# A change to a kernel

A Trainium2 kernel in raw Bass. Each change is traced through the code before it is run; then its result is given, and at the end why.

## The inputs

From the reference program:

~~~python
kernel_name = 'mk_metaformer_d1_conv_nhwc768_r2_ca2980'
~~~

The reference program's inputs, by name, type and shape:

~~~text
x: float32 [1, 48, 48, 384]
L0_conv_qkv_w: float32 [384, 1152]
L0_conv_qkv_b: float32 [1152]
L0_conv_proj_w: float32 [384, 384]
L0_conv_proj_b: float32 [384]
L0_conv_rel_pos_h: float32 [95, 32]
L0_conv_rel_pos_w: float32 [95, 32]
L0_ffn_Wg: float32 [384, 8]
L0_ffn_bg: float32 [8]
L0_ffn_W1: float32 [8, 384, 1536]
L0_ffn_b1: float32 [8, 1536]
L0_ffn_W2: float32 [8, 1536, 384]
L0_ffn_b2: float32 [8, 384]
~~~

## The kernel

This version passes the check below. Parts that the changes do not touch are left out, as marked.

~~~python
from contextlib import ExitStack
import concourse.bass as bass
from concourse import mybir
F32 = mybir.dt.float32
F32R = mybir.dt.float32r
ACT = mybir.ActivationFunctionType
ALU = mybir.AluOpType
AX = mybir.AxisListType
P = 128
SIDE = 48
S = SIDE * SIDE
C = 384
KC = C // P
HEADS = 12
HD = C // HEADS
TILES = S // P
TB = 384
BLOCKS = S // TB
TPB = TB // P
# ... lines 20 to 26 left out
def phase_qkv(nc, x, qkv_w, qkv_b, qkv_b_t, qk_hi_d, qk_lo_d, v_d):
    GT = 6
    LN_STEPS = 7
    with ExitStack() as ctx:
        def sb(name, shape, dt=F32):
            return ctx.enter_context(nc.sbuf_tensor(name, shape, dt))
        def sem(name):
            return ctx.enter_context(nc.semaphore(name))
# ... lines 35 to 47 left out
        ident = sb("ident", [P, P])
# ... lines 49 to 54 left out
        ps_t = ctx.enter_context(nc.psum_tensor("ps_t", [P, KC, 512], F32))
# ... lines 56 to 85 left out
        def _(sp):
# ... lines 87 to 91 left out
            sp.dma_start(b_v[:], qkv_b[2 * C:3 * C].rearrange("(a n) -> a n", a=1).broadcast_to([P, C])).then_inc(bv_in, 16)
            sp.wait_ge(ident_ok, 3)
            for i in range(0, BLOCKS // 2):
                for par in range(2):
# ... lines 96 to 103 left out
                    sp.dma_start(v_dv[:, :, bass.ds(blk * TPB * VW, TPB * VW)],
                                 v_sb[:].bitcast(F32).rearrange("p h t w -> p h (t w)")[:, :, bass.ds(blk * TPB * VW, TPB * VW)]).then_inc(st_out[par], 16)
# ... lines 106 to 108 left out
        def _(pool):
            for par in range(2):
                pool.sem_inc(st_out[par], 48)
            pool.memset(ident[:], 0.0).then_inc(ident_ok, 1)
# ... lines 113 to 117 left out
            pool.tensor_tensor(w_lo[:, :, 2 * C:3 * C], w_raw[:, :, 2 * C:3 * C], w_hi[:, :, 2 * C:3 * C].bitcast(F32),
                               ALU.subtract).then_inc(wv_lo_ok, 1)
        @block.scalar
        def _(act):
# ... lines 122 to 124 left out
            def turned_hi(blk, par):
                act.wait_ge(turned, blk + 1)
                act.copy(xt_hi[par][:], ps_t[:, :, 0:TB]).then_inc(xt_hi_ok, 1)
            def projected(i, par, last=False):
# ... lines 129 to 138 left out
                for t in range(TPB):
                    act.wait_ge(vf_ok, TPB * blk + TPB + t + 1)
# ... lines 141 to 144 left out
            for n in range(3):
# ... lines 146 to 148 left out
                else:
                    act.copy(w_hi[:, :, cols], w_raw[:, :, cols]).then_inc(w_hi_ok, 1)
# ... lines 151 to 159 left out
        def _(dve):
            def row(blk, t):
                return x_sb[:, bass.ds(TPB * blk + t, 1), :].rearrange("p a c -> p (a c)")
            def step(ins, blk, n):
                ins.then_inc(ln_own, 1)
                dve.wait_ge(ln_own, LN_STEPS * blk + n)
            def measured(blk, par):
# ... lines 167 to 173 left out
                dve.tensor_scalar(veps[par][:], mv[par][:, :, 1], LN1_EPS, None, ALU.add).then_inc(ln_step, 1)
# ... lines 175 to 186 left out
            def turned_lo(blk, par):
                dve.wait_ge(xt_hi_ok, blk + 1)
                dve.tensor_tensor(xt_lo[par][:], ps_t[:, :, 0:TB], xt_hi[par][:].bitcast(F32),
                                  ALU.subtract).then_inc(xt_lo_ok, 1)
            def projected(i, par, last=False):
                blk = 2 * i + par
                for m in range(QK_TILES):
# ... lines 194 to 198 left out
                    dve.scalar_tensor_tensor(qk_lo[par][:, m, :], ps_y[:, m % 3, 0:TB], b_qk[:, m:m + 1],
                                             qk_hi[par][:, m, :].bitcast(F32), ALU.add, ALU.subtract).then_inc(lo_ok, 1)
                if not last:
                    turned_lo(blk + 1, 1 - par)
                for t in range(TPB):
                    dve.wait_ge(y_ok, OPB * blk + QK_TILES + t + 1)
                    dve.tensor_tensor(v_f[:, t, :], ps_y[:, t, 0:TB], b_v[:], ALU.add).then_inc(vf_ok, 1)
                for t in range(TPB):
                    dve.wait_ge(hi_ok, OPB * blk + QK_TILES + t + 1)
                    tile = bass.ds(TPB * blk + t, 1)
                    dve.tensor_tensor(v_sb[:, :, tile, HD:2 * HD],
                                      v_f[:, t, :].rearrange("p (h a d) -> p h a d", a=1, d=HD),
                                      v_sb[:, :, tile, 0:HD].bitcast(F32), ALU.subtract).then_inc(lo_ok, 1)
            dve.sem_inc(vf_ok, TPB)
# ... lines 213 to 216 left out
            dve.tensor_scalar(b_qk[:, KC:QK_TILES], b_qk[:, KC:QK_TILES], SCALE, None, ALU.mult).then_inc(b_scaled, 1)
# ... lines 218 to 220 left out
            dve.scalar_tensor_tensor(w_lo[:, :, C:2 * C], w_raw[:, :, C:2 * C], SCALE, w_hi[:, :, C:2 * C].bitcast(F32),
                                     ALU.mult, ALU.subtract).then_inc(w_lo_ok, 1)
# ... lines 223 to 232 left out
        def _(pe):
# ... lines 234 to 240 left out
            def projected(blk, par, last_block=False):
                pe.wait_ge(xt_lo_ok, blk + 1)
                hi, lo = xt_hi[par], xt_lo[par]
                for m in range(QK_TILES):
                    if m < 3:
                        pe.wait_ge(vf_ok, TPB * blk + m + 1)
                    else:
                        pe.wait_ge(lo_ok, OPB * blk + m - 2)
                    cut = slice(m * P, (m + 1) * P)
# ... lines 250 to 256 left out
                for t in range(TPB):
                    pe.wait_ge(lo_ok, OPB * blk + t + 4)
                    cut = slice(t * P, (t + 1) * P)
# ... lines 260 to 284 left out
SPLIT_EARLY = 2
# ... lines 286 to 292 left out
def one_hots(pool, key_hi, key_rest, hot, done):
    made = 0
    half = SIDE // 2
# ... lines 296 to 315 left out
def phase_rel(nc, rel_t, qk_hi_d, qk_lo_d, rel_hi_d, rel_lo_d, room, key_hi, key_rest):
    with ExitStack() as ctx:
        def sb(name, shape, dt=F32):
            return ctx.enter_context(nc.sbuf_tensor(name, shape, dt))
        def sem(name):
            return ctx.enter_context(nc.semaphore(name))
# ... lines 322 to 341 left out
        ps = ctx.enter_context(nc.psum_tensor("ps", [P, RINGS, CPB, WIDE], F32))
# ... lines 343 to 425 left out
        def _(act):
            act.wait_ge(tab_in, 48)
            act.copy(tab_hi[:], tab_raw[:]).then_inc(tab_hi_ok, 1)
            for g in range(0, GROUPS):
                for f in range(FILLS):
# ... lines 431 to 434 left out
                    act.copy(places(out_hi[a], f), results(f)).then_inc(r_hi, 1)
        @block.vector
        def _(dve):
# ... lines 438 to 440 left out
            dve.scalar_tensor_tensor(tab[:], tab_hi[:].bitcast(F32), neg_lo[0:K3, :], tab_raw[:], ALU.mult, ALU.add).then_inc(tab_ok, 1)
            for g in range(0, GROUPS):
                for f in range(FILLS):
                    a = ORDER[f // (FILLS // 2)]
                    dve.wait_ge(r_hi, FILLS * g + f + 1)
                    dve.tensor_tensor(places(out_lo[a], f), results(f), places(out_hi[a], f).bitcast(F32),
                                      ALU.subtract).then_inc(r_lo, 1)
def phase_attention(nc, qk_hi_d, qk_lo_d, rel_hi_d, rel_lo_d, v_d, m_d, o_d, sums_d, rec_d,
                    key_hi0, key_rest0, far, room, x, proj_w, proj_b, x1, stats):
    with ExitStack() as ctx:
        def sb(name, shape, dt=F32):
            return ctx.enter_context(nc.sbuf_tensor(name, shape, dt))
        def sem(name):
            return ctx.enter_context(nc.semaphore(name))
# ... lines 455 to 464 left out
        ident = sb("ident2", [P, P])
# ... lines 466 to 480 left out
        raw = nc.alloc_sbuf_tensor_at("raw_weights", [P, KC * C + C + 2], F32, offset=ROOM_AT + KC * S * 4)
# ... lines 482 to 487 left out
        ps_o = ctx.enter_context(nc.psum_tensor("ps_o", [P, 2, 512], F32))
# ... lines 489 to 530 left out
        TPQ = TILES // QBLOCKS
# ... lines 532 to 546 left out
        def low(engine, n, par, idx):
            r = (2 * par + idx) % RING
            engine.wait_ge(f_ok, n + 3)
            engine.tensor_tensor(p_lo[r][:], p_f[idx % 2], p_hi[r][:].bitcast(F32),
                                 ALU.subtract).then_inc(lo_done(0, idx)[0], 1)
# ... lines 552 to 556 left out
        def _(sp):
            def load_hi(h, par):
# ... lines 559 to 562 left out
                sp.dma_start(query_hi[par][HD:P, :].bitcast(F32), rel_hi_d[bass.ds(h, 1), :, :].rearrange("a r n -> (a r) n")).then_inc(hi_in[par], 16)
            def load_kv(h, par):
# ... lines 565 to 567 left out
                sp.dma_start(val[par][:].bitcast(F32).rearrange("p t w -> p (t w)"), v_d[bass.ds(h, 1), :, :].rearrange("a p n -> (a p) n")).then_inc(kv_in[par], 16)
# ... lines 569 to 580 left out
            def load_max(h, b):
# ... lines 582 to 585 left out
                sp.dma_start(query_rest[b][TOP - 1:TOP, :, :].bitcast(F32),
                             row.rearrange("r (a n) -> r a n", a=1).broadcast_to([1, VARIANTS, QB])).then_inc(rest_in[b], 16)
            def store(h, par, b):
# ... lines 589 to 591 left out
                sp.dma_start(o_d[bass.ds(h * HD, HD), b * QB:(b + 1) * QB], o_t[g][0:HD, :, :].rearrange("r c n -> r (c n)")).then_inc(high_out[g], 16)
# ... lines 593 to 603 left out
            def load_x(g):
                rows = slice(g * TPQ, (g + 1) * TPQ)
                sp.wait_ge(scaled, QBLOCKS * (g + 1))
                sp.dma_start(x1[:, rows, :], x.rearrange("(t p) c -> p t c", p=P)[:, rows, :]).then_inc(x_in[g], 16)
# ... lines 608 to 669 left out
        def _(pool):
            pool.memset(ident[:], 0.0).then_inc(ident_ok, 1)
# ... lines 672 to 675 left out
            def joined(n):
# ... lines 677 to 679 left out
                pool.dma_start(o_d[h * HD:(h + 1) * HD, b * QB:(b + 1) * QB], o_t[g][HD:2 * HD, :, :].rearrange("r c n -> r (c n)"),
                               accum_op=ALU.add).then_inc(low_out[g], 16)
# ... lines 682 to 725 left out
        def _(pe):
            def half(tp, s, c, ps):
# ... lines 728 to 751 left out
            def tail(kind, t):
# ... lines 753 to 759 left out
                if kind == "all":
                    pe.wait_ge(low_ok, t + 1)
                    hi, lo = part_hi[t % len(part_hi)], lows[:, :, t * P:(t + 1) * P]
# ... lines 763 to 765 left out
                else:
                    b, c, cut = t // TPQ, t % TPQ // TPB, slice(t % TPB * P, (t % TPB + 1) * P)
# ... lines 768 to 812 left out
            for s in range(UNITS - SHIFT):
# ... lines 814 to 817 left out
                for b in range(2):
                    if s == TILES * (b + 1) + 3:
# ... lines 820 to 822 left out
                        pe.transpose(ps_o[0:6, b, 0:P], neg_m[b][:], ident[:]).then_inc(turned, 1)
# ... lines 824 to 834 left out
        def _(act):
            def exps(h, par, idx, turn=None):
# ... lines 837 to 841 left out
                if turn is not None:
                    act.copy(neg_mt[turn][:], ps_s[0:6, bank, TB:TB + P]).then_inc(negt_ok, 1)
# ... lines 844 to 846 left out
            def head(h, par, last=False):
                for k in range(UNITS):
                    if k % TILES == TILES - 1:
# ... lines 850 to 852 left out
                        if last:
# ... lines 854 to 859 left out
                            for c in range(2):
                                act.copy(ot_hi[:, c, :], ps_o[0:VW, c, 0:TB]).then_inc(acc_a, 1)
                        else:
# ... lines 863 to 865 left out
                            act.copy(o_t[g][:, 0, :], ps_o[0:VW, 0, 0:TB]).then_inc(acc_a, 1)
# ... lines 867 to 871 left out
            for b in range(2):
                act.wait_ge(turned, b + 1)
                act.copy(neg_mt[b][:], ps_o[0:6, b, 0:P]).then_inc(negt_ok, 1)
# ... lines 875 to 882 left out
        def _(dve):
# ... lines 884 to 896 left out
            def low_weights(n):
                hi, lo, source = ((w_hi, w_lo, raw_w), (own_w_hi, own_w_lo, raw_own))[n]
                dve.wait_ge(w_split, 2)
                dve.tensor_tensor(lo[:], source, hi[:].bitcast(F32), ALU.subtract).then_inc(w_low, 1)
            def scale(n):
# ... lines 902 to 909 left out
                dve.tensor_tensor(room[0:rows, c, cols], room[0:rows, c, cols], share[0:rows, c, cols], ALU.mult).then_inc(scaled, 1)
            def low_part(t):
                dve.wait_ge(part_ok, t + 1)
                piece = room[:, 0:KC, t * P:(t + 1) * P]
                dve.tensor_tensor(lows[:, :, t * P:(t + 1) * P], piece, part_hi[t % len(part_hi)].bitcast(F32), ALU.subtract).then_inc(low_ok, 1)
            def added(kind, t):
                n = number_of[kind, t]
                if kind == "all":
# ... lines 918 to 920 left out
                    dve.tensor_tensor(x1[:, t, :], ps_m[:, n % 2, 0:C], x1[:, t, :], ALU.add).then_inc(evicted, 1)
                else:
# ... lines 923 to 926 left out
                    dve.scalar_tensor_tensor(x1[:, t, :], ps_m[:, n % 2, 0:C], rec[:, t:t + 1], x1[:, t, :], ALU.mult, ALU.add).then_inc(evicted, 1)
# ... lines 928 to 932 left out
            def head(h, par, last=False):
                for k in range(UNITS):
                    if k % TILES == TILES - 1:
# ... lines 936 to 938 left out
                        if last:
                            for c in range(2):
                                dve.wait_ge(acc_a, ACC + 2 * b + c + 1)
                                dve.tensor_tensor(ot_lo[:, c, :], ps_o[0:VW, c, 0:TB], ot_hi[:, c, :].bitcast(F32),
                                                  ALU.subtract).then_inc(acc_d, 1)
                        else:
# ... lines 945 to 947 left out
                            dve.tensor_copy(o_t[g][:, 1, :], ps_o[0:VW, 1, 0:TB]).then_inc(acc_d, 1)
# ... lines 949 to 985 left out
            for idx in range(LOW_LEAD):
                if idx % POOL_EVERY < POOL_EVERY - 1:
                    low(dve, idx, 0, idx)
# ... lines 989 to 992 left out
EXPERTS = 8
TOP_K = 2
FF = 4 * C
CHUNKS = 3
FCH = FF // CHUNKS
FB = FCH // P
PIECE = KC * FCH
# ... lines 1000 to 1006 stand in the diff
RING_AT = 81888
HALF = 4 * CHUNKS * PIECE
# ... lines 1009 to 1012 left out
class Place:
    def __init__(self, nc, at, end):
        self.nc, self.at, self.end = nc, at, end
    def __call__(self, name, shape, dt=F32):
        t = self.nc.alloc_sbuf_tensor_at(name, shape, dt, offset=self.at)
        size = 4
        for n in shape[1:]:
            size *= n
        self.at += -(-size // 32) * 32
        assert self.at <= self.end, (name, self.at, self.end)
        return t
def needs(engine, sem, n):
    if n > 0:
        engine.wait_ge(sem, n)
class Sparse:
    def __init__(self, nc, ctx, w1_u, b1_t, w2_u, b2, out, x1, stats):
        def sem(name):
            return ctx.enter_context(nc.semaphore(name))
        sb = Place(nc, PERSIST_AT, RING_AT)
        self.w1_u, self.b1_t, self.w2_u, self.b2 = w1_u, b1_t, w2_u, b2
        self.out = out[0:S, :]
        self.out_all = out
# ... lines 1035 to 1040 stand in the diff
        self.at_half = sb("at_half", [1, SLOTS], mybir.dt.int32)
        self.at_piece = sb("at_piece", [1, SLOTS], mybir.dt.int32)
        self.at_bias = sb("at_bias", [1, SLOTS], mybir.dt.int32)
        self.ends = sb("ends", [1, EXPERTS], mybir.dt.int32)
        self.free_at = sb.at
        self.stats = stats
        self.ring = nc.alloc_sbuf_tensor_at("w_ring", [P, 2 * HALF], F32R, offset=RING_AT)
        self.x1 = x1
        self.b_in = sem("b_in3")
        self.raw_in = [sem(f"raw_in{i}") for i in range(RAWS)]
        self.split_hi = sem("split_hi")
        self.w_ok = sem("w_ok")
        self.xn_out = [sem(f"xn_out{i}") for i in range(2)]
        self.x1_out = sem("x1_out")
    def load_piece(self, sp, i):
        e, part = i // PIECES, i % PIECES
        src = (self.w1_u, self.w2_u)[part % 2]
        u = e * CHUNKS + part // 2
        sp.dma_start(self.raw[i % RAWS][:], src[u:u + 1, :, :].rearrange("a p n -> (a p) n")).then_inc(self.raw_in[i % RAWS], 16)
    def split_piece(self, engine, i):
        e, part = i // PIECES, i % PIECES
        base = (1 - e % 2) * HALF + part % 2 * (2 * CHUNKS * PIECE) + part // 2 * PIECE
        hi = self.ring[:, base:base + PIECE]
        lo = self.ring[:, base + CHUNKS * PIECE:base + (CHUNKS + 1) * PIECE]
        raw = self.raw[i % RAWS][:]
# ... lines 1066 to 1072 stand in the diff
            return ctx.enter_context(nc.semaphore(name))
        x1, stats, ident = moe.x1, moe.stats, moe.ident
        TK = TOP_K * TILES
        I32 = mybir.dt.int32
        early = Place(nc, ROOM_AT, PERSIST_AT)
        xn = [early(f"xnn{i}", [P, TPB, C]) for i in range(2)]
        xt_hi = [early(f"xtt_hi{i}", [P, KC, TB], F32R) for i in range(2)]
        xt_lo = [early(f"xtt_lo{i}", [P, KC, TB], F32R) for i in range(2)]
# ... lines 1081 to 1097 stand in the diff
        g_raw = sb("g_raw", [P, KC, EXPERTS])
        g_hi = sb("g_hi", [P, KC, EXPERTS], F32R)
        g_lo = sb("g_lo", [P, KC, EXPERTS], F32R)
# ... lines 1101 to 1103 left out
        root = sb("root2", [P, TILES])
        rstd = sb("rstd2", [P, TILES])
        nt = sb("nt2", [P, TILES])
# ... lines 1107 to 1113 stand in the diff
        upto = sb("upto", [P, EXPERTS, TILES])
        count = sb("count", [P, EXPERTS, TILES])
        over = sb("over", [P, EXPERTS, TILES])
# ... lines 1117 to 1120 left out
        own_k = sb("own_k", [P, TOP_K, TILES, EXPERTS])
        prod = sb("prod", [P, TOP_K, TILES, EXPERTS])
        pos = sb("pos", [P, TK])
        tmp = sb("tmp", [P, TK])
        tile_at = sb("tile_at", [P, TK])
        row_at = sb("row_at", [P, TK])
        g_k = sb("g_k", [P, TK])
        gk_hi = sb("gk_hi", [P, TK], F32R)
        gk_lo = sb("gk_lo", [P, TK], F32R)
        token = sb("token", [P, TK])
        each_row = sb("each_row", [P, P])
        each_tile = sb("each_tile", [P, ROWS])
# ... lines 1133 to 1138 left out
        e_s = again("e_s", [P, SLOTS])
        odd_s = again("odd_s", [P, SLOTS])
        found = again("found", [P, 3, ROWS])
        dump = again("dump", [P, SLOTS])
        ps_t = [ctx.enter_context(nc.psum_tensor(f"ps_t{i}", [P, KC, 512], F32)) for i in range(2)]
        ps_g = ctx.enter_context(nc.psum_tensor("ps_g", [P, 2, 512], F32))
        w_in = sem("g_in")
        b2_in = sem("b2_in")
        ident_ok = sem("ident_ok3")
        const_ok = sem("const_ok")
        w_hi_ok = sem("gw_hi_ok")
        w_lo_ok = sem("gw_lo_ok")
        b2_hi_ok = sem("b2_hi_ok")
        b2_lo_ok = sem("b2_lo_ok")
# ... lines 1153 to 1158 left out
        tlo_ok = sem("tlo_ok")
        l_ok = sem("l_ok")
        lt_ok = sem("lt_ok")
# ... lines 1162 to 1182 stand in the diff
            for blk in range(BLOCKS):
                if 2 <= blk < 2 + SPLIT_EARLY:
                    sp.wait_ge(moe.w_ok, blk - 1)
                    moe.load_piece(sp, RAWS + blk - 2)
                sp.wait_ge(xn_ok, blk + 1)
                sp.dma_start(xn_d.rearrange("(t p) c -> p t c", p=P)[:, blk * TPB:(blk + 1) * TPB, :], xn[blk % 2][:]).then_inc(moe.xn_out[blk % 2], 16)
# ... lines 1189 to 1198 stand in the diff
                               pattern=[[-1, P]], channel_multiplier=1).then_inc(ident_ok, 1)
            pool.memset(ones_raw[:], 1.0).then_inc(const_ok, 1)
            pool.memset(same_e[:], 1.0).then_inc(const_ok, 1)
            pool.memset(turn[:], 1.0).then_inc(const_ok, 1)
            pool.iota(many[:], [[P, TILES]], base=0, channel_multiplier=0, allow_small_or_imprecise_dtypes=True).then_inc(const_ok, 1)
            pool.memset(one_e[:], 1.0)
            pool.iota(each_row[:], [[1, P]], base=0, channel_multiplier=0, allow_small_or_imprecise_dtypes=True)
            pool.iota(each_tile[:], [[P, ROWS]], base=0, channel_multiplier=0, allow_small_or_imprecise_dtypes=True)
            pool.iota(each_slot[:], [[1, SLOTS]], base=0, channel_multiplier=0, allow_small_or_imprecise_dtypes=True)
# ... lines 1208 to 1214 stand in the diff
            pool.memset(same_e[:, :, 0:1], 0.0)
# ... lines 1216 to 1228 stand in the diff
                pe.wait_ge(xn_ok, blk + 1)
                for k in range(KC):
                    for t in range(TPB):
                        last = pe.transpose(ps_t[par][:, k, t * P:(t + 1) * P], xn[par][:, t, k * P:(k + 1) * P], ident[:])
                last.then_inc(t_ok, 1)
            pe.wait_ge(ident_ok, 2)
            def step(i, par, last=False):
                blk = 2 * i + par
                pe.wait_ge(tlo_ok, blk + 1)
                if not last:
                    transposed(blk + 2, par)
                pe.wait_ge(lt_ok, blk + 1)
                for n, (w, v) in enumerate([(g_hi, xt_hi), (g_lo, xt_hi), (g_hi, xt_lo)]):
                    for k in range(KC):
                        logits = pe.matmul(ps_g[0:EXPERTS, par, 0:TB], w[:, k, :], v[par][:, k, :],
                                           start=(n + k == 0), stop=(n == 2 and k == KC - 1))
                logits.then_inc(l_ok, 1)
# ... lines 1246 to 1252 left out
                step(BLOCKS // 2 - 1, par, last=True)
            pe.wait_ge(lt_ok, BLOCKS + 2)
            for t in range(TILES):
# ... lines 1256 to 1284 stand in the diff
            act.dma_start(g_b[:], gate_b.rearrange("(n a) -> n a", a=1)).then_inc(w_in, 16)
            act.wait_ge(root_in, 1)
# ... lines 1287 to 1294 stand in the diff
            def logits_out(blk, par):
                act.wait_ge(l_ok, blk + 1)
                act.activation(logit_t[:, bass.ds(blk * TB, TB)], ps_g[0:EXPERTS, par, 0:TB], ACT.Identity,
# ... lines 1298 to 1302 left out
                    logits_out(2 * i + par, par)
                    turned_hi(2 * i + par + 2, par)
            for par in range(2):
# ... lines 1306 to 1319 stand in the diff
            def step(ins):
                n_own[0] += 1
                ins.then_inc(own, 1)
                dve.wait_ge(own, n_own[0])
# ... lines 1324 to 1327 left out
            dve.tensor_scalar(veps[:], mv[:, :, 1], LN2_EPS, None, ALU.add).then_inc(root_in, 1)
            dve.wait_ge(root_ok, 1)
            step(dve.reciprocal(rstd[:], root[:]))
            step(dve.tensor_tensor(nt[:], rstd[:], rstd[:], ALU.mult))
            step(dve.tensor_tensor(nt[:], nt[:], veps[:], ALU.mult))
            step(dve.tensor_scalar(nt[:], nt[:], -0.5, 1.5, ALU.mult, ALU.add))
            step(dve.tensor_tensor(rstd[:], rstd[:], nt[:], ALU.mult))
            def normalised(blk, par):
                for t in range(TPB):
                    tile = bass.ds(TPB * blk + t, 1)
                    last = dve.tensor_scalar(xn[par][:, t, :], x1[:, tile, :].rearrange("p a c -> p (a c)"),
                                             mv[:, tile, 0:1].rearrange("p a c -> p (a c)"), rstd[:, tile],
                                             ALU.subtract, ALU.mult)
                last.then_inc(xn_ok, 1)
            def turned_lo(blk, par):
                dve.wait_ge(thi_ok, blk + 1)
                dve.tensor_tensor(xt_lo[par][:], ps_t[par][:, :, 0:TB], xt_hi[par][:].bitcast(F32),
                                  ALU.subtract).then_inc(tlo_ok, 1)
# ... lines 1346 to 1348 left out
            dve.tensor_tensor(g_lo[:], g_raw[:], g_hi[:].bitcast(F32), ALU.subtract).then_inc(w_lo_ok, 1)
# ... lines 1350 to 1356 left out
            def over_e(v):
                return v.rearrange("p (t a) -> p t a", a=1).broadcast_to(each)
# ... lines 1359 to 1361 left out
            dve.tensor_tensor(gate[:], logits, over_e(top[:]), ALU.subtract).then_inc(e_in, 1)
            dve.wait_ge(e_ok, 1)
            step(dve.tensor_reduce(top[:], gate_e[:], AX.X, ALU.add))
            step(dve.reciprocal(top[:], top[:]))
            step(dve.tensor_tensor(gate[:], gate_e[:], over_e(top[:]), ALU.mult))
            for s in range(EXPERTS):
                for lo_e, hi_e, op in ((0, s + 1, ALU.is_gt), (s + 1, EXPERTS, ALU.is_ge)):
                    if lo_e < hi_e:
                        last = dve.tensor_tensor(beats[:, s, :, lo_e:hi_e],
                                                 gate[:, :, s:s + 1].broadcast_to([P, TILES, hi_e - lo_e]),
                                                 gate[:, :, lo_e:hi_e], op)
# ... lines 1373 to 1379 stand in the diff
            both = [P, TOP_K, TILES, EXPERTS]
            def shared(v):
                return v.rearrange("p (k t) e -> p k t e", k=1).broadcast_to(both)
            step(dve.tensor_tensor(prod[:], own_k[:], shared(gate[:]), ALU.mult))
            step(dve.tensor_reduce(g_k[:], prod[:].rearrange("p k t e -> p (k t) e"), AX.X, ALU.add))
# ... lines 1385 to 1391 stand in the diff
            dve.tensor_tensor(count[:].rearrange("p e t -> p (e t)"), flat, total, ALU.subtract)
            step(dve.tensor_tensor(over[:], upto[:, :, TILES - 1:TILES].broadcast_to([P, EXPERTS, TILES]),
                                   many[:].rearrange("p (a t) -> p a t", a=1).broadcast_to([P, EXPERTS, TILES]), ALU.is_gt))
            dve.tensor_tensor(count[:].rearrange("p e t -> p (e t)"), count[:].rearrange("p e t -> p (e t)"),
                              ps_g[:, 0, 0:EXPERTS * TILES], ALU.add)
            step(dve.tensor_reduce(tiles_e[:], over[:], AX.X, ALU.add))
            step(dve.tensor_tensor_scan(ends_f[:], one_e[:], tiles_e[:], 0.0, ALU.mult, ALU.add))
            dve.tensor_scalar(moe.ends[:], ends_f[0:1, :], float(CHUNKS), float(1 - CHUNKS), ALU.mult, ALU.add)
            step(dve.tensor_tensor(base_e[:], ends_f[:], tiles_e[:], ALU.subtract))
            step(dve.tensor_scalar(base_e[:], base_e[:], float(P), None, ALU.mult))
            step(dve.tensor_tensor(count[:], count[:], base_e[:].rearrange("p (e a) -> p e a", a=1).broadcast_to([P, EXPERTS, TILES]), ALU.add))
            places = count[:].rearrange("p e t -> p t e").rearrange("p (k t) e -> p k t e", k=1).broadcast_to(both)
            step(dve.tensor_tensor(prod[:], own_k[:], places, ALU.mult))
            step(dve.tensor_reduce(pos[:], prod[:].rearrange("p k t e -> p (k t) e"), AX.X, ALU.add))
            step(dve.tensor_scalar(tmp[:], pos[:], -(P / 2 - 0.25), None, ALU.add))
            step(dve.tensor_scalar(tmp[:], tmp[:], MIDDLE, None, ALU.add))
            step(dve.tensor_scalar(tile_at[:], tmp[:], -MIDDLE, None, ALU.add))
            step(dve.tensor_tensor(row_at[:], pos[:], tile_at[:], ALU.subtract))
# ... lines 1410 to 1436 stand in the diff
            step(dve.tensor_copy(found[:].rearrange("p a n -> p (a n)"), ps_t[1][:, 0, 0:3 * ROWS]))
            dve.tensor_tensor(moe.gate_s[:], found[:, 0, 0:SLOTS], found[:, 1, 0:SLOTS], ALU.add)
            dve.tensor_scalar(moe.gidx[:], found[:, 2, 0:SLOTS], -1.0, 0.0, ALU.add, ALU.max)
            step(dve.tensor_scalar(dump[:], found[:, 2, 0:SLOTS], 0.0, spare[:], ALU.is_equal, ALU.mult))
            dve.scalar_tensor_tensor(moe.sidx[:], found[:, 2, 0:SLOTS], -1.0, dump[:], ALU.add, ALU.add)
def phase_experts(nc, xn_d, moe):
# ... lines 1443 to 1445 left out
    with ExitStack() as ctx:
        def sem(name):
            return ctx.enter_context(nc.semaphore(name))
        sb = Place(nc, ROOM_AT, PERSIST_AT)
        x_g = [sb(f"x_g{i}", [P, C]) for i in range(G_RING - 1)]
        x_g.append(Place(nc, moe.free_at, RING_AT)("x_g_last", [P, C]))
        xt_hi = [sb(f"xg_hi{i}", [P, KC, P], F32R) for i in range(2)]
        xt_lo = [sb(f"xg_lo{i}", [P, KC, P], F32R) for i in range(2)]
        xt_f = sb("xg_f", [P, KC, P])
        z_sb = [sb(f"z_sb{i}", [P, FB, P]) for i in range(2)]
        h_f = [sb(f"h_f{i}", [P, FB, P]) for i in range(2)]
# ... lines 1457 to 1462 stand in the diff
        ps_x = ctx.enter_context(nc.psum_tensor("ps_x", [P, 512], F32))
        x_in = [sem(f"xg_in{i}") for i in range(G_RING)]
        x_t = sem("x_t")
# ... lines 1466 to 1470 left out
        hf_ok = sem("hf_ok")
        hhi_ok = sem("hhi_ok")
        hlo_ok = sem("hlo_ok")
# ... lines 1474 to 1484 stand in the diff
            def gather(s):
                needs(pool, x_t, s - G_RING + 1)
                pool.indirect_dma_start(out=x_g[s % G_RING][:], out_offset=None, in_=xn_d[:, :],
                                        in_offset=bass.IndirectOffsetOnAxis(ap=moe.gidx[:, s:s + 1], axis=0),
                                        bounds_check=S - 1, oob_is_err=True).then_inc(x_in[s % G_RING], 16)
            def x_low(s):
                pool.wait_ge(xf_ok, s + 1)
                pool.tensor_tensor(xt_lo[s % 2][:], xt_f[:], xt_hi[s % 2][:].bitcast(F32), ALU.subtract).then_inc(xlo_ok, 1)
            def h_low(u):
                pool.wait_ge(hhi_ok, u + 1)
                pool.tensor_tensor(h_lo[u % H_RING][:], h_f[u % 2][:], h_hi[u % H_RING][:].bitcast(F32), ALU.subtract).then_inc(hlo_ok, 1)
            def scatter(s):
                pool.wait_ge(ye_ok, s + 1)
                needs(pool, sc_out, 16 * s)
                pool.indirect_dma_start(out=moe.out_all[:, :], out_offset=bass.IndirectOffsetOnAxis(ap=moe.sidx[:, s:s + 1], axis=0),
                                        in_=y_sb[s % 2][:], in_offset=None, bounds_check=S + P - 1, oob_is_err=True,
# ... lines 1501 to 1506 stand in the diff
            pool.wait_ge(moe.x1_out, 16 * BLOCKS)
            for u in range(UNITS_F + 2):
# ... lines 1509 to 1519 left out
        def _(pe):
            at_half, at_piece = {}, {}
# ... lines 1522 to 1528 stand in the diff
                for k in range(KC):
                    last = pe.transpose(ps_x[:, k * P:(k + 1) * P], x_g[s % G_RING][:, k * P:(k + 1) * P], moe.ident[:])
                last.then_inc(x_t, 1)
            def up(u):
                s, c = u // CHUNKS, u % CHUNKS
# ... lines 1534 to 1540 stand in the diff
                        cols = bass.ds(at_half[s] + ((part * CHUNKS + c) * PIECE + k * FCH), FCH)
                        last = pe.matmul(ps_z[:, u % 2, :], v[s % 2][:, k, :], moe.ring[:, cols], start=(n == 0), stop=(n == 8))
                        n += 1
                last.then_inc(z_ok, 1)
            def turn_z(u):
                pe.wait_ge(zc_ok, u + 1)
                needs(pe, hf_ok, u - 1)
                for b in range(FB):
                    last = pe.transpose(ps_h[:, u % 2, b, :], z_sb[u % 2][:, b, :], moe.ident[:])
                last.then_inc(t_ok, 1)
            def down(u):
                s, c = u // CHUNKS, u % CHUNKS
# ... lines 1553 to 1559 stand in the diff
                        cols = bass.ds(at_half[s] + ((2 * CHUNKS + part * CHUNKS + c) * PIECE + b * C), C)
# ... lines 1561 to 1569 stand in the diff
                    up(u)
                ahead = u // CHUNKS + 1
                if ahead < SLOTS and u % CHUNKS == 1:
# ... lines 1573 to 1582 left out
        def _(act):
            at_bias = {}
            def x_out(s):
                act.wait_ge(x_t, s + 1)
                needs(act, z_ok, CHUNKS * (s - 1))
                act.copy(xt_hi[s % 2][:].rearrange("p k n -> p (k n)"), ps_x[:, 0:C])
                needs(act, xlo_ok, s)
                act.copy(xt_f[:].rearrange("p k n -> p (k n)"), ps_x[:, 0:C]).then_inc(xf_ok, 1)
            def z_out(u):
                act.wait_ge(z_ok, u + 1)
                needs(act, t_ok, u - 1)
                act.copy(z_sb[u % 2][:].rearrange("p b n -> p (b n)"), ps_z[:, u % 2, :]).then_inc(zc_ok, 1)
            def gelus(u):
                s, c = u // CHUNKS, u % CHUNKS
                if c == 0:
                    at_bias[s] = act.value_load(moe.at_bias[0:1, s:s + 1], min_val=0, max_val=FF // P * (EXPERTS - 1))
# ... lines 1599 to 1604 left out
            def h_high(u):
                act.wait_ge(hf_ok, u + 1)
                needs(act, y_ok, u - H_RING + 1)
                act.copy(h_hi[u % H_RING][:], h_f[u % 2][:]).then_inc(hhi_ok, 1)
            def y_out(s):
                act.wait_ge(y_ok, CHUNKS * s + CHUNKS)
                needs(act, sc_out, 16 * (s - 1))
                act.activation(y_sb[s % 2][:], ps_o[:, s % 2, 0:C], ACT.Copy, scale=moe.gate_s[:, s:s + 1]).then_inc(ye_ok, 1)
# ... lines 1613 to 1637 left out
def program(nc, x, qkv_w, qkv_b, qkv_b_t, proj_w, proj_b, rel_t, gate_w, gate_b, w1_u, b1_t, w2_u, b2, out):
# ... lines 1639 to 1652 left out
    with ExitStack() as ctx:
        room = ctx.enter_context(nc.sbuf_tensor("room", [P, HPT, S], F32))
        x1 = nc.alloc_sbuf_tensor_at("x1", [P, TILES, C], F32, offset=RING_AT)
        stats = nc.alloc_sbuf_tensor_at("x1_stats", [P, TILES, 6], F32, offset=STATS_AT)
        with ExitStack() as keys:
            far = [keys.enter_context(nc.sbuf_tensor("key_hi1", [P, S], F32R)),
                   keys.enter_context(nc.sbuf_tensor("key_rest1", [TOP, S], F32R)),
                   keys.enter_context(nc.sbuf_tensor("query_hi1", [P, S], F32R))]
            keys.enter_context(nc.sbuf_tensor("margin", [P, (RING_AT - PERSIST_AT) // 4 - 3 * S], F32))
# ... lines 1662 to 1666 left out
        moe = Sparse(nc, ctx, w1_u, b1_t, w2_u, b2, out, x1, stats)
# ... lines 1668 to 1696 left out
~~~

## The check

Each version is built for the chip and then run in the instruction-level simulator with its race detector on. The run must end, and the outputs must be finite and agree with the reference within bounds. A version can fail by a data race, a semaphore race, a deadlock, NaN or inf, wrong values, a read of memory that it has not written, or a refusal by the build. The simulator fills memory that was never written with NaN and refuses most reads of bytes that still belong to an earlier tile. The race detector takes semaphore waits and drains, with what follows from them, as order. Queue order serves between TensorE's matmuls and transposes, except in the row-tile case below; on another engine it does not order a compute instruction's write after an earlier compute instruction's read, whatever the distance. It also counts as data races, when nothing orders them, two engines on one PSUM bank and 32-partition quadrant, reads included; two matmuls from different row tiles of one tiling mode into one bank and quadrant; and two Pool instructions in which different Q7 cores both read or both write the same 16 partitions, the cores being counted from each operand's start partition. A wait on an engine's compute instruction covers its earlier compute instructions. Most reads of SBUF or PSUM bytes last written under another tensor's name are refused, padding included.

## Change 1, to the kernel above

~~~diff
--- before.py
+++ after.py
@@ -1000,7 +1000,9 @@
 SLOTS = 43
 ROWS = SLOTS + 1
 PIECES = 2 * CHUNKS
-RAWS = 4
+RAWS = 2
+STEP = C // PIECES
+B2_ROWS = 33
 MIDDLE = 1.5 * 2.0 ** 30
 ROOM_AT = 16512
 PERSIST_AT = ROOM_AT + HPT * S * 4
@@ -1035,6 +1037,7 @@
         self.raw = [sb(f"w_raw{i}_", [P, PIECE]) for i in range(RAWS)]
         self.b1_sb = sb("b1_sb", [P, EXPERTS * FF // P])
         self.ident = sb("ident3", [P, P])
+        self.b2_rows = sb("b2_rows", [B2_ROWS, EXPERTS * C], F32R)
         self.gate_s = sb("gate_s", [P, SLOTS])
         self.gidx = sb("gidx", [P, SLOTS], mybir.dt.int32)
         self.sidx = sb("sidx", [P, SLOTS], mybir.dt.int32)
@@ -1066,7 +1069,7 @@
         engine.wait_ge(self.raw_in[i % RAWS], 16 * (i // RAWS) + 16)
         engine.tensor_copy(hi, raw).then_inc(self.split_hi, 1)
         engine.wait_ge(self.split_hi, i + 1)
-        engine.tensor_tensor(lo, raw, hi.bitcast(F32), ALU.subtract).then_inc(self.w_ok, 1)
+        engine.tensor_tensor(lo, raw, hi.bitcast(F32), ALU.subtract).then_inc(self.w_ok, STEP)
 def phase_gates(nc, gate_w, gate_b, xn_d, moe):
     with ExitStack() as ctx:
         def sem(name):
@@ -1081,17 +1084,13 @@
         logit_t = early("logit_t", [EXPERTS, S])
         late = Place(nc, ROOM_AT, PERSIST_AT)
         is_row = late("is_row", [P, TK, P], F32R)
-        comb_hi = late("comb_hi", [EXPERTS, S], F32R)
-        comb_lo = late("comb_lo", [EXPERTS, S], F32R)
         sb = Place(nc, WORK_AT, FIRST_AT)
+        told_at = sb.at
         told = sb("told", [P, TK, 3, ROWS], F32R)
         beats_at = sb.at
         beats = sb("beats", [P, EXPERTS, TILES, EXPERTS])
         again = Place(nc, beats_at, sb.at)
-        bt = [sb(f"bt{i}", [P, C]) for i in range(2)]
-        b2_raw = sb("b2_raw", [EXPERTS, C])
-        b2_hi = sb("b2_hi", [EXPERTS, C], F32R)
-        b2_lo = sb("b2_lo", [EXPERTS, C], F32R)
+        b2_raw = Place(nc, told_at, beats_at)("b2_raw", [B2_ROWS, EXPERTS * C])
         ones_raw = sb("ones_raw", [P, P])
         before = sb("before", [P, P], F32R)
         ones = sb("ones", [P, P], F32R)
@@ -1107,7 +1106,6 @@
         gate = sb("gate", [P, TILES, EXPERTS])
         gate_e = sb("gate_e", [P, TILES, EXPERTS])
         rank = sb("rank", [P, TILES, EXPERTS])
-        comb = sb("comb", [P, TILES, EXPERTS])
         top = sb("top", [P, TILES])
         sel = sb("sel", [P, EXPERTS, TILES], F32R)
         same_e = sb("same_e", [P, EXPERTS, TILES])
@@ -1162,21 +1160,16 @@
         g_ok = sem("g_ok")
         e_in = sem("e_in")
         e_ok = sem("e_ok")
-        comb_ok = sem("comb_ok")
         sel_ok = sem("sel_ok")
         count_ok = sem("count_ok")
-        ct_ok = sem("ct_ok")
-        chi_ok = sem("chi_ok")
-        clo_ok = sem("clo_ok")
-        b_ok = sem("b_ok")
-        bt_ok = sem("bt_ok")
-        x1_ok = sem("x1_ok3")
         told_ok = sem("told_ok")
         found_ok = sem("found_ok")
         block = ctx.enter_context(nc.Block())
         @block.sync
         def _(sp):
-            sp.dma_start(b2_raw[:], moe.b2).then_inc(b2_in, 16)
+            sp.wait_ge(const_ok, 1)
+            for r in (0, B2_ROWS - 1):
+                sp.dma_start(b2_raw[r:r + 1, :], moe.b2.rearrange("(a e) c -> a (e c)", a=1)).then_inc(b2_in, 16)
             for i in range(RAWS):
                 moe.load_piece(sp, i)
             sp.dma_start(moe.b1_sb[:], moe.b1_t).then_inc(moe.b_in, 16)
@@ -1189,10 +1182,10 @@
             sp.wait_ge(moe.b_in, 16)
             for blk in range(BLOCKS):
                 tiles = slice(blk * TPB, (blk + 1) * TPB)
-                sp.wait_ge(x1_ok, TPB * (blk + 1))
                 sp.dma_start(moe.out.rearrange("(t p) c -> p t c", p=P)[:, tiles, :], x1[:, tiles, :]).then_inc(moe.x1_out, 16)
         @block.gpsimd
         def _(pool):
+            pool.memset(b2_raw[:], 0.0).then_inc(const_ok, 1)
             pool.memset(ident[:], 0.0).then_inc(ident_ok, 1)
             pool.wait_ge(ident_ok, 1)
             pool.affine_select(out=ident[:], in_=ident[:], compare_op=ALU.not_equal, fill=1.0, base=0,
@@ -1208,7 +1201,7 @@
             pool.iota(spare[:], [[0, 1]], base=S + 1, channel_multiplier=1, allow_small_or_imprecise_dtypes=True)
             pool.iota(token[:].rearrange("p (k t) -> p k t", k=TOP_K), [[0, TOP_K], [P, TILES]], base=1, channel_multiplier=1,
                       allow_small_or_imprecise_dtypes=True)
-            pool.wait_ge(const_ok, 4)
+            pool.wait_ge(const_ok, 5)
             pool.affine_select(out=before[:], in_=ones_raw[:], compare_op=ALU.is_gt, fill=0.0, base=0,
                                pattern=[[1, P]], channel_multiplier=-1)
             pool.tensor_copy(ones[:], ones_raw[:])
@@ -1216,13 +1209,11 @@
             for e in range(1, EXPERTS - 1, 2):
                 pool.memset(turn[:, e:e + 1], -1.0)
             pool.memset(many[:, 0:1], -1.0).then_inc(const_ok, 1)
+            pool.wait_ge(const_ok, 6)
             pool.wait_ge(b2_hi_ok, 1)
-            pool.tensor_tensor(b2_lo[:], b2_raw[:], b2_hi[:].bitcast(F32), ALU.subtract).then_inc(b2_lo_ok, 1)
-            for i in range(SPLIT_EARLY):
-                moe.split_piece(pool, i)
-            for t in range(TILES):
-                pool.wait_ge(bt_ok, t + 1)
-                pool.tensor_tensor(x1[:, t, :], x1[:, t, :], bt[t % 2][:], ALU.add).then_inc(x1_ok, 1)
+            low = moe.b2_rows[B2_ROWS - 1:B2_ROWS, :]
+            pool.tensor_tensor(low, b2_raw[B2_ROWS - 1:B2_ROWS, :], low.bitcast(F32), ALU.subtract).then_inc(b2_lo_ok, 1)
+            pool.wait_ge(b2_lo_ok, 1)
         @block.tensor
         def _(pe):
             def transposed(blk, par):
@@ -1256,29 +1247,17 @@
                 last = pe.transpose(ps_g[:, 0, t * EXPERTS:(t + 1) * EXPERTS], logit_t[:, t * P:(t + 1) * P],
                                     ident[0:EXPERTS, 0:EXPERTS])
             last.then_inc(g_ok, 1)
-            pe.wait_ge(const_ok, 5)
+            pe.wait_ge(const_ok, 6)
             pe.wait_ge(sel_ok, 1)
             flat = sel[:].rearrange("p e t -> p (e t)")
             pe.matmul(ps_g[:, 1, 0:EXPERTS * TILES], ones[:], flat, start=True, stop=True)
             pe.matmul(ps_g[:, 0, 0:EXPERTS * TILES], before[:], flat, start=True, stop=True).then_inc(count_ok, 1)
-            pe.wait_ge(comb_ok, 1)
-            for t in range(TILES):
-                last = pe.transpose(ps_t[t // 12][0:EXPERTS, t % 12 // 4, t % 4 * P:(t % 4 + 1) * P], comb[:, t, :], ident[:])
-            last.then_inc(ct_ok, 1)
-            pe.wait_ge(clo_ok, 2)
-            pe.wait_ge(b2_lo_ok, 1)
-            for t in range(TILES):
-                needs(pe, bt_ok, t - 2)
-                cut = slice(t * P, (t + 1) * P)
-                for n, (v, w) in enumerate([(comb_hi, b2_hi), (comb_hi, b2_lo), (comb_lo, b2_hi)]):
-                    last = pe.matmul(ps_t[0][:, t % 3, 0:C], v[:, cut], w[:], start=(n == 0), stop=(n == 2))
-                last.then_inc(b_ok, 1)
-                if t == 5:
-                    pe.wait_ge(told_ok, 1)
-                    for k in range(TK):
-                        last = pe.matmul(ps_t[1][:, 0, 0:3 * ROWS], is_row[:, k, :], told[:, k, :, :].rearrange("p a n -> p (a n)"),
-                                         start=(k == 0), stop=(k == TK - 1))
-                    last.then_inc(found_ok, 1)
+            for half in range(TOP_K):
+                pe.wait_ge(told_ok, half + 1)
+                for k in range(half * TILES, (half + 1) * TILES):
+                    last = pe.matmul(ps_t[1][:, 0, 0:3 * ROWS], is_row[:, k, :], told[:, k, :, :].rearrange("p a n -> p (a n)"),
+                                     start=(k == 0), stop=(k == TK - 1))
+            last.then_inc(found_ok, 1)
         @block.scalar
         def _(act):
             act.dma_start(g_raw[:], gate_w.rearrange("(k p) n -> p k n", p=P)).then_inc(w_in, 16)
@@ -1287,8 +1266,8 @@
             act.activation(root[:], veps[:], ACT.Sqrt).then_inc(root_ok, 1)
             act.wait_ge(w_in, 32)
             act.copy(g_hi[:], g_raw[:]).then_inc(w_hi_ok, 1)
-            act.wait_ge(b2_in, 16)
-            act.copy(b2_hi[:], b2_raw[:]).then_inc(b2_hi_ok, 1)
+            act.wait_ge(b2_in, 32)
+            act.copy(moe.b2_rows[:], b2_raw[:]).then_inc(b2_hi_ok, 1)
             def turned_hi(blk, par):
                 act.wait_ge(t_ok, blk + 1)
                 act.copy(xt_hi[par][:], ps_t[par][:, :, 0:TB]).then_inc(thi_ok, 1)
@@ -1306,14 +1285,6 @@
                 logits_out(BLOCKS - 2 + par, par)
             act.wait_ge(e_in, 1)
             act.activation(gate_e[:], gate[:], ACT.Exp).then_inc(e_ok, 1)
-            act.wait_ge(ct_ok, 1)
-            for i, n in ((0, 12), (1, 6)):
-                view = ps_t[i][0:EXPERTS, :, :].rearrange("e b n -> e (b n)")
-                act.copy(comb_hi[:, 12 * P * i:12 * P * i + n * P], view[:, 0:n * P]).then_inc(chi_ok, 1)
-            for t in range(TILES):
-                act.wait_ge(b_ok, t + 1)
-                needs(act, x1_ok, t - 1)
-                act.copy(bt[t % 2][:], ps_t[0][:, t % 3, 0:C]).then_inc(bt_ok, 1)
         @block.vector
         def _(dve):
             n_own = [0]
@@ -1373,7 +1344,6 @@
             step(last)
             step(dve.tensor_reduce(rank[:].rearrange("p t e -> p (t e)"), beats[:].rearrange("p s t e -> p (t e) s"), AX.X, ALU.add))
             dve.tensor_scalar(sel[:].rearrange("p e t -> p t e"), rank[:], TOP_K - 0.5, None, ALU.is_lt).then_inc(sel_ok, 1)
-            dve.scalar_tensor_tensor(comb[:], rank[:], TOP_K - 0.5, gate[:], ALU.is_lt, ALU.mult).then_inc(comb_ok, 1)
             for k in range(TOP_K):
                 last = dve.tensor_scalar(own_k[:, k, :, :], rank[:], float(k), None, ALU.is_equal)
             step(last)
@@ -1385,7 +1355,7 @@
             step(dve.tensor_copy(gk_hi[:], g_k[:]))
             dve.tensor_tensor(gk_lo[:], g_k[:], gk_hi[:].bitcast(F32), ALU.subtract)
             dve.wait_ge(count_ok, 1)
-            dve.wait_ge(const_ok, 5)
+            dve.wait_ge(const_ok, 6)
             total = ps_g[:, 1, 0:EXPERTS * TILES]
             flat = upto[:].rearrange("p e t -> p (e t)")
             step(dve.tensor_tensor_scan(flat, same_e[:].rearrange("p e t -> p (e t)"), total, 0.0, ALU.mult, ALU.add))
@@ -1410,27 +1380,26 @@
             by_tile = [P, TK, ROWS]
             def along(v, shape):
                 return v.rearrange("p (n a) -> p n a", a=1).broadcast_to(shape)
+            dve.wait_ge(b2_lo_ok, 1)
             step(dve.tensor_tensor(told[:, :, 2, :], along(tile_at[:], by_tile),
                                    each_tile[:].rearrange("p (a n) -> p a n", a=1).broadcast_to(by_tile), ALU.is_equal))
             for par in range(2):
                 dve.wait_ge(moe.xn_out[par], 16 * BLOCKS // 2)
-            dve.tensor_tensor(is_row[:], along(row_at[:], [P, TK, P]),
-                              each_row[:].rearrange("p (a n) -> p a n", a=1).broadcast_to([P, TK, P]), ALU.is_equal)
-            dve.tensor_tensor(told[:, :, 0, :], told[:, :, 2, :].bitcast(F32), along(gk_hi[:].bitcast(F32), by_tile), ALU.mult)
-            step(dve.tensor_tensor(told[:, :, 1, :], told[:, :, 2, :].bitcast(F32), along(gk_lo[:].bitcast(F32), by_tile), ALU.mult))
-            dve.tensor_tensor(told[:, :, 2, :], told[:, :, 2, :].bitcast(F32), along(token[:], by_tile), ALU.mult).then_inc(told_ok, 1)
-            for i, n in ((0, 12), (1, 6)):
-                dve.wait_ge(chi_ok, i + 1)
-                view = ps_t[i][0:EXPERTS, :, :].rearrange("e b n -> e (b n)")
-                cut = slice(12 * P * i, 12 * P * i + n * P)
-                dve.tensor_tensor(comb_lo[:, cut], view[:, 0:n * P], comb_hi[:, cut].bitcast(F32), ALU.subtract).then_inc(clo_ok, 1)
+            for half in range(TOP_K):
+                some = slice(half * TILES, (half + 1) * TILES)
+                rows_of, tiles_of = [P, TILES, P], [P, TILES, ROWS]
+                dve.tensor_tensor(is_row[:, some, :], along(row_at[:, some], rows_of),
+                                  each_row[:].rearrange("p (a n) -> p a n", a=1).broadcast_to(rows_of), ALU.is_equal)
+                dve.tensor_tensor(told[:, some, 0, :], told[:, some, 2, :].bitcast(F32), along(gk_hi[:, some].bitcast(F32), tiles_of), ALU.mult)
+                step(dve.tensor_tensor(told[:, some, 1, :], told[:, some, 2, :].bitcast(F32), along(gk_lo[:, some].bitcast(F32), tiles_of), ALU.mult))
+                dve.tensor_tensor(told[:, some, 2, :], told[:, some, 2, :].bitcast(F32), along(token[:, some], tiles_of), ALU.mult).then_inc(told_ok, 1)
             by_slot = [P, SLOTS, EXPERTS - 1]
             step(dve.tensor_tensor(passed[:], along(each_slot[:], by_slot),
                                    ends_f[:, 0:EXPERTS - 1].rearrange("p (a e) -> p a e", a=1).broadcast_to(by_slot), ALU.is_ge))
             step(dve.tensor_tensor(turned[:], passed[:], turn[:].rearrange("p (a e) -> p a e", a=1).broadcast_to(by_slot), ALU.mult))
             dve.tensor_reduce(e_s[:], passed[:], AX.X, ALU.add)
             step(dve.tensor_reduce(odd_s[:], turned[:], AX.X, ALU.add))
-            dve.tensor_scalar(moe.at_piece[:], e_s[0:1, :], float(PIECES), None, ALU.mult)
+            dve.tensor_scalar(moe.at_piece[:], e_s[0:1, :], float(C), None, ALU.mult)
             dve.tensor_scalar(moe.at_bias[:], e_s[0:1, :], float(FF // P), None, ALU.mult)
             dve.tensor_scalar(moe.at_half[:], odd_s[0:1, :], -float(HALF), float(HALF), ALU.mult, ALU.add)
             dve.wait_ge(found_ok, 1)
@@ -1457,6 +1426,8 @@
         h_hi = [sb(f"h_hi{i}", [P, FB, P], F32R) for i in range(H_RING)]
         h_lo = [sb(f"h_lo{i}", [P, FB, P], F32R) for i in range(H_RING)]
         y_sb = [sb(f"y_sb{i}", [P, C]) for i in range(2)]
+        ones = sb("ones3", [B2_ROWS, P], F32R)
+        ones_f = sb("ones3_f", [B2_ROWS, P])
         ps_z = ctx.enter_context(nc.psum_tensor("ps_z", [P, 2, 512], F32))
         ps_h = ctx.enter_context(nc.psum_tensor("ps_h", [P, 2, FB, P], F32))
         ps_o = ctx.enter_context(nc.psum_tensor("ps_o3", [P, 2, 512], F32))
@@ -1474,11 +1445,12 @@
         y_ok = sem("y_ok4")
         ye_ok = sem("ye_ok")
         sc_out = sem("sc_out")
+        ones_ok = sem("ones_ok")
         block = ctx.enter_context(nc.Block())
         @block.sync
         def _(sp):
             for i in range(RAWS + SPLIT_EARLY, EXPERTS * PIECES):
-                sp.wait_ge(moe.w_ok, i - RAWS + 1)
+                sp.wait_ge(moe.w_ok, STEP * (i - RAWS + 1))
                 moe.load_piece(sp, i)
         @block.gpsimd
         def _(pool):
@@ -1501,6 +1473,10 @@
                                         compute_op=ALU.add).then_inc(sc_out, 16)
             for par in range(2):
                 pool.wait_ge(moe.xn_out[par], 16 * BLOCKS // 2)
+            pool.memset(ones_f[:], 1.0).then_inc(ones_ok, 1)
+            pool.wait_ge(ones_ok, 1)
+            pool.tensor_copy(ones[:], ones_f[:]).then_inc(ones_ok, 1)
+            pool.wait_ge(ones_ok, 2)
             for s in range(G_RING):
                 gather(s)
             x_low(0)
@@ -1522,7 +1498,7 @@
             def load_half(s):
                 at_half[s] = pe.value_load(moe.at_half[0:1, s:s + 1], min_val=0, max_val=HALF)
             def load_piece_count(s):
-                at_piece[s] = pe.value_load(moe.at_piece[0:1, s:s + 1], min_val=0, max_val=PIECES * (EXPERTS - 1))
+                at_piece[s] = pe.value_load(moe.at_piece[0:1, s:s + 1], min_val=0, max_val=C * (EXPERTS - 1))
             def turn_x(s):
                 pe.wait_ge(x_in[s % G_RING], 16 * (s // G_RING) + 16)
                 needs(pe, xf_ok, s)
@@ -1534,7 +1510,7 @@
                 if c == 0:
                     pe.wait_ge(xlo_ok, s + 1)
                 needs(pe, zc_ok, u - 1)
-                pe.wait_ge(moe.w_ok, at_piece[s] + (2 * c + 1))
+                pe.wait_ge(moe.w_ok, at_piece[s] + STEP * (2 * c + 1))
                 n = 0
                 for v, part in ((xt_hi, 0), (xt_lo, 0), (xt_hi, 1)):
                     for k in range(KC):
@@ -1553,7 +1529,7 @@
                 pe.wait_ge(hlo_ok, u + 1)
                 if c == 0:
                     needs(pe, ye_ok, s - 1)
-                pe.wait_ge(moe.w_ok, at_piece[s] + (2 * c + 2))
+                pe.wait_ge(moe.w_ok, at_piece[s] + STEP * (2 * c + 2))
                 n = 0
                 for v, part in ((h_hi, 0), (h_hi, 1), (h_lo, 0)):
                     for b in range(FB):
@@ -1561,9 +1537,12 @@
                         last = pe.matmul(ps_o[:, s % 2, 0:C], v[u % H_RING][:, b, :], moe.ring[:, cols],
                                          start=(c == 0 and n == 0), stop=(c == CHUNKS - 1 and n == 3 * FB - 1))
                         n += 1
+                if c == 0:
+                    last = pe.matmul(ps_o[:, s % 2, 0:C], ones[:], moe.b2_rows[:, bass.ds(at_piece[s], C)], start=False, stop=False)
                 last.then_inc(y_ok, 1)
             load_half(0)
             load_piece_count(0)
+            pe.wait_ge(ones_ok, 2)
             turn_x(0)
             for u in range(UNITS_F + 2):
                 if u < UNITS_F:
~~~

### Trace

1. Hunks in order.
- Constants: RAWS 4→2, STEP = 384/6 = 64, B2_ROWS = 33.
- Sparse: new persistent `b2_rows` [33, 3072] F32R.
- `split_piece`: w_ok rises by STEP.
- phase_gates buffers: `comb*`, `bt`, `b2_hi`, `b2_lo` go; `b2_raw` becomes [33, 3072] at `told_at`.
- Semaphores comb_ok, ct_ok, chi_ok, clo_ok, b_ok, bt_ok, x1_ok go.
- sp: waits const_ok, then two row DMAs of b2; the x1 store loses its x1_ok wait.
- pool: memset of b2_raw first; const_ok counts move up by one; b2 low row computed; the loop of `split_piece` calls and the x1 additions go.
- pe: comb transposes and bias matmuls go; the `found` matmuls run in two halves.
- act: b2_in 32, copy into b2_rows; comb copies and bt copies go.
- dve: comb goes, wait on b2_lo_ok before told, two told halves, at_piece in units of C.
- phase_experts: `ones`, `ones_f`, ones_ok, w_ok waits scaled by STEP, bias matmul into ps_o.

2. Persistent space. With HPT = 4, PERSIST_AT = 16512 + 4·2304·4 = 53376, RING_AT − PERSIST_AT = 28512 and `margin` is 216 floats, which is positive; HPT = 4 fits. PIECE = 3·512 = 1536, so a raw is 6144 bytes. Two raws fewer free 12288 bytes, and b2_rows takes 3072·4 = 12288. The sum is 24576 + 384 + 512 + 6·192 + 32 = 26656 as before, and x_g_last adds 1536: 28192 ≤ 28512.

3. b2_raw space: told is 36·3·44·4 = 19008 bytes, b2_raw is 12288. It fits in its Place. The experts' area grows by 2·512 bytes within 36864. G_RING and H_RING stand in left-out lines; with 4 and 3 the sum would be 35840 + 1024 = 36864, which still meets `self.at <= self.end`. This total rests on unseen constants.

4. b2 chain. Does every read row of b2_raw get written under that name? The pool memset covers all 33 partitions and raises const_ok to 1. sp waits for 1, then writes rows 0 and 32, 16 + 16. act waits b2_in 32, copies all to b2_rows and raises b2_hi_ok. The pool waits b2_hi_ok 1, then subtracts on partition 32 alone, a legal start, SBUF only. The result raises b2_lo_ok; dve waits it before `told` overwrites these bytes. The act read of b2_raw precedes b2_hi_ok, which precedes b2_lo_ok. This chain is ordered.

5. const_ok counts. Increments: memset b2_raw 1, ones_raw, same_e, turn, many → 5, and `many[:, 0:1]` → 6. The pool waits 5 then 6, pe and dve wait 6. The totals agree.

6. The told halves. Half 0 writes is_row[:, 0:18] and told's first 18 tiles, told_ok 1; half 1 gives told_ok 2. pe waits 1 for k = 0..17 and 2 for k = 18..35, with start at k = 0 and stop at k = 35, all into ps_t[1] bank 0. Nothing else writes that bank between. Half 1's slot 2 product reads told[:, some, 2, :], completed by the earlier step. These are consistent.

7. The removed pool loop. The deleted lines are `for i in range(SPLIT_EARLY): moe.split_piece(pool, i)`. SPLIT_EARLY is still 2 and the diff does not touch it. Who waits for those splits? The sp queue of phase_gates keeps:
`if 2 <= blk < 2 + SPLIT_EARLY: sp.wait_ge(moe.w_ok, blk - 1)` and then `moe.load_piece(sp, RAWS + blk - 2)`.
Trips: blk 0 and blk 1 skip the wait and store xn after xn_ok 1 and 2. At blk 2 sp waits for moe.w_ok ≥ 1. w_ok is raised only in `split_piece`, whose first call, for i = 0, was the pool's. The diff adds no call to it.

8. Could a left-out line split piece 0? In the passing version the pool split pieces 0 and 1 with `engine.wait_ge(self.split_hi, i + 1)`, counts 1 and 2. A second split of the same pieces elsewhere would make the split_hi counts wrong and w_ok run ahead of the pieces, and that version passes. So unseen calls can only be for i ≥ 2, as `range(RAWS + SPLIT_EARLY, ...)` in the experts' sp also indicates. For i = 2 the helper needs raw_in[0] ≥ 32, which is the second load into raw[0]. That load is the one blocked behind sp's wait at blk 2. Even without it, the first unseen split would raise split_hi to 1 and wait for 3.

9. Following the stop. sp stands at blk 2 with w_ok 0. It never issues the stores for blk 2 to 5, so moe.xn_out[0] and xn_out[1] stay at 16 each. dve executes `dve.wait_ge(moe.xn_out[par], 16 * BLOCKS // 2)`, that is 48, and cannot pass; pe waits for told_ok, which dve would raise. The Block cannot end, so phase_experts, where the other splits run, is not reached. Does the STEP of 64 help? Only if some split completes; none does. The wait is not conditional, so this holds on every schedule.

10. Remaining places, briefly. The x1 store by sp without x1_ok: x1 is no longer modified in this phase, so only earlier writes matter. `b2_rows` as moving operand: K = 33 partitions in both `ones` and b2_rows, 384 columns within bank s % 2, start=False after the chunk's first matmul, so it adds. Rows 1 to 31 hold zeros. at_piece = 384·e serves both as column and as 6·e pieces times 64, with max 2688 as declared. `ones` is written by the pool and pe waits ones_ok 2. `last` then raises y_ok on the bias matmul, still once for each unit.

11. Weighing. The bias arithmetic, the aliasing of b2_raw with told, and the counts hold. The deleted splits of pieces 0 and 1 leave sp waiting on w_ok with no producer in this phase, and that is met on every schedule. A build refusal would need a tighter experts' area than the likely exact fit, and no race shows ahead of it. The forecast is a hang in phase_gates at sp's block 2.

Verdict before the run: it deadlocks (chance of passing: 4 in 100).

### Result

The version deadlocked.

~~~text
DeadlockException: Deadlock detected!
simulate(): machine quiescent with 60 timeline(s) still parked — deadlock:
  core 0 I-20179: parked on SemWait { wait: SyncWait { sync_type: semaphore, id: 198, ant_name: Some("w_ok"), wait_mode: sem_ge_imm, wait_value: Some(1), wait_reg: None }, receive_overhead_ns: 0 }
  core 0 I-20295: parked on SemWait { wait: SyncWait { sync_type: semaphore, id: 213, ant_name: Some("xn_ok2"), wait_mode: sem_ge_imm, wait_value: Some(5), wait_reg: None }, receive_overhead_ns: 29 }
~~~

## Trying a fix

Steps 7 to 9 found this fault: `w_ok` ≥ 1 is sp's wait at blk 2, and `xn_ok2` ≥ 5 is pe's in `transposed(4, 0)`. The pool must split pieces 0 and 1 again. With STEP, count 2 would pass before piece 1 is split, so that wait needs scaling.

~~~diff
--- before.py
+++ after.py
@@ -1176,5 +1176,5 @@
             for blk in range(BLOCKS):
                 if 2 <= blk < 2 + SPLIT_EARLY:
-                    sp.wait_ge(moe.w_ok, blk - 1)
+                    sp.wait_ge(moe.w_ok, STEP * (blk - 1))
                     moe.load_piece(sp, RAWS + blk - 2)
                 sp.wait_ge(xn_ok, blk + 1)
@@ -1215,4 +1215,6 @@
             pool.tensor_tensor(low, b2_raw[B2_ROWS - 1:B2_ROWS, :], low.bitcast(F32), ALU.subtract).then_inc(b2_lo_ok, 1)
             pool.wait_ge(b2_lo_ok, 1)
+            for i in range(SPLIT_EARLY):
+                moe.split_piece(pool, i)
         @block.tensor
         def _(pe):
~~~

The pool raises `w_ok` to 64 and 128, which release the loads of pieces 2 and 3 only after `raw[0]` and `raw[1]` have been read. The splits follow `pool.wait_ge(b2_lo_ok, 1)`, so the one-row subtract on partition 32 is complete before other Q7 cores use those partitions. No space total changes. The remaining risk is in phase_experts, which the failing run never reached: left-out waits on `w_ok`, or the new bias matmul. Chance of passing: 85 in 100.

The patched version passed the check.

The run confirms that the two hunks together cure the hang, and that `phase_experts`, with the bias matmul and any wait on `w_ok` in its left-out lines, ends with values within the bounds in the simulator (the patched version was not run on a chip). It takes back only the deletion of the early split calls, so the bias rework stays. The `STEP * (blk - 1)` hunk was not tested alone, so its need rests on the code.

## Why change 1 failed

The rule comes from the code: a wait for a count needs an increment that can reach it, and the count must be reached only when the awaited work is done. Before the change the pool's loop over `range(SPLIT_EARLY)` supplied the increments for pieces 0 and 1, and each increment was 1, so the kept waits matched one piece each. A chip would hang too, since nothing in the phase raises `w_ok` (not run).

The trace in hindsight. Step 7 decided it by tracing the kept wait to the deleted calls. Step 9 is false in part: "dve executes `dve.wait_ge(moe.xn_out[par], 16 * BLOCKS // 2)`, that is 48, and cannot pass; pe waits for told_ok". The message has a wait for `xn_ok2` at 5, likely the name behind `xn_ok`, so that semaphore stopped at 4 of 6. PE was held in the block loop, and the vector engine likely was too, at a left-out wait for a free xn buffer.

Step 8 argued about unseen calls by inference; the restored calls fit it. Step 3 assumed ring sizes from left-out lines; the build went through, which settles the space doubt. The trace missed that, with increments of 64, the unscaled wait for 2 would pass before piece 1 is split, so that the load of piece 3 could overwrite `raw[1]` too early. The unscaled wait for 1 would still be right. The patched version scales both.

To carry over. When a block is deleted that also held a helper's calls, check that every wait on the semaphores the helper raises still has enough increments that can run before it. When an increment's size changes, check each wait on that semaphore: its count must be reachable, and must stay out of reach until the awaited work is done.
